# A change to a kernel

A Trainium2 kernel in Tile. Each change is traced through the code before it is run; then its result is given, and at the end why.

## The inputs

From the reference program:

~~~python
kernel_name = 'mk_cond_resid_d1_seqx_r2_324d77'
_drawn_inputs = setup_inputs
def setup_inputs(seed: int=0):
    np.random.seed(seed)
    _w = jnp.asarray
    def _rec_inputs():
        import jax
        import jax.numpy as jnp
        _rk = jax.random.key(seed)
        x = 7.22e-05 + 1 * jax.random.normal(jax.random.fold_in(_rk, 1), (16, 512, 1024), jnp.float32)
        _lenS = 512 - jax.random.randint(jax.random.fold_in(_rk, 7), (16,), 0, max(1, 512 // 4) + 1, jnp.int32)
        _lenS2 = 512 - jax.random.randint(jax.random.fold_in(_rk, 8), (16,), 0, max(1, 512 // 4) + 1, jnp.int32)
        cond_2048 = jax.random.bernoulli(jax.random.fold_in(_rk, 11), 0.5063, (16, 1024)).astype(jnp.float32)
        return (x, cond_2048)
    x, cond_2048 = _rec_inputs()
    def _L0_cond_setup():
        import jax, jax.numpy as jnp
        import numpy as np
        NH = 8
        NEG = -1e+30
        key = jax.random.key(seed)
        k1, k2, k3, k4 = jax.random.split(key, 4)
        B, D, T = (4, 512, 1024)
        x = jax.random.normal(k1, (B, D, T), dtype=jnp.float32)
        mask = jax.random.randint(k2, (B, T), 0, 2).astype(jnp.float32)
        lim = float(np.sqrt(6.0 / (D + D)))
        Wq = jax.random.uniform(k3, (D, D), dtype=jnp.float32, minval=-lim, maxval=lim)
        Wo = jax.random.uniform(k4, (D, D), dtype=jnp.float32, minval=-lim, maxval=lim)
        return {'x': x, 'mask': mask, 'Wq': Wq, 'Wo': Wo}
    _L0_cond_all = _L0_cond_setup()
    _L0_cond_in = {k: v for k, v in _L0_cond_all.items() if k in ('Wq', 'Wo')}
    del _L0_cond_all
    return {'x': x, 'cond_2048': cond_2048, 'L0_cond_Wq': _L0_cond_in['Wq'], 'L0_cond_Wo': _L0_cond_in['Wo']}
def setup_inputs(seed=0):
    import zlib
    import numpy as np
    out = dict(_drawn_inputs(seed))
    spreads = {}
    factors = {}
    for name, (base, spread) in spreads.items():
        noise = np.random.default_rng([zlib.crc32(name.encode()), seed]).standard_normal(out[name].shape)
        drawn = base * np.exp(spread * noise) if base else spread * noise
        out[name] = jnp.asarray(drawn.astype(out[name].dtype))
    for name, factor in factors.items():
        out[name] = (out[name] * factor).astype(out[name].dtype)
    return out
~~~

## The kernel

This version passes the check below. Parts that the changes do not touch are left out, as marked.

~~~python
from contextlib import ExitStack, contextmanager
import numpy as np
import concourse.bacc as bacc
import concourse.bass as bass
import concourse.tile as tile
from concourse import mybir
from concourse.bass_utils import run_bass_kernel_spmd
from concourse.masks import make_identity
F32 = mybir.dt.float32
F32R = mybir.dt.float32r
F16 = mybir.dt.float16
I32 = mybir.dt.int32
AF = mybir.ActivationFunctionType
ALU = mybir.AluOpType
AX = mybir.AxisListType
PS = bass.MemoryType.PSUM
P = 128
D = 512
T = 1024
H = 8
DK = 64
NP = H // 2
DC = D // P
TB = T // P
SCALE = 0.125
NEG = -1.0e30
C = 544
# ... lines 28 to 30 left out
NB = TB + 1
# ... lines 32 to 38 left out
HPO = 300
FIRST = {544: 40, 528: 54, 512: 0}
class Fast:
    def __init__(self, ctx, tc, x, x_nat, mask_t, wq_t, wo_t, out):
        self.tc, self.nc = tc, tc.nc
        self.x, self.x_nat, self.out = x, x_nat, out
        self.B = B = x.shape[0] // T
        self.wide = [512 if b in (0, B - 2, B - 1) else C if b < 5 else 528 for b in range(B)]
        self.kept = [C if b < B - 2 else 512 for b in range(B)]
        pool = lambda name, bufs, **k: ctx.enter_context(tc.tile_pool(name=name, bufs=bufs, **k))
        self.const = pool("const", 1)
        self.one = pool("one", 1)
        self.dram = pool("dram", 8, space=bass.MemoryType.DRAM)
        self.ps_m = pool("ps_m", 2, space=PS)
        self.begun = ExitStack()
# ... lines 54 to 59 stand in the diff
        self.exp, self.pool = [], []
        self.paced, self.beat = False, None
        self.urgent, self.spare = [], []
        self.soon = []
        self.w, self.raw = {}, {}
        self.src = {"q": wq_t, "o": wo_t}
        self.setup(mask_t)
    def sb(self, shape, dt, tag, bufs=1):
        return self.one.tile(shape, dt, tag=tag, bufs=bufs, name=tag)
    def pm(self, shape):
        return self.ps_m.tile(shape, F32, tag="m", name="pm")
    def setup(self, mask_t):
        nc, const = self.nc, self.const
        B = self.B
        fixed = self.fixed = lambda name, shape, dt=F32: const.tile(shape, dt, name=name)
        self.mt = fixed("mt", [P, B, TB])
        nc.sync.dma_start(out=self.mt, in_=mask_t)
        self.tri = fixed("tri", [P, P], F16)
        nc.vector.memset(self.tri, 1.0)
        nc.gpsimd.affine_select(out=self.tri, in_=self.tri, pattern=[[1, P]], compare_op=ALU.is_gt, fill=0.0,
                                base=0, channel_multiplier=-1)
        self.on16 = fixed("on16", [P, P], F16)
        nc.vector.memset(self.on16, 1.0)
        def iota(name, shape, pattern, base=0, mult=0, dt=F32):
            t = fixed(name, shape, dt)
            nc.gpsimd.iota(t, pattern=pattern, base=base, channel_multiplier=mult,
                           allow_small_or_imprecise_dtypes=True)
            return t
        self.tok = iota("tok", [P, TB], [[P, TB]], 0, 1)
        self.kk = iota("kk", [P, NB - 1], [[P, NB - 1]], P, 0)
        self.kk_kept = fixed("kk_kept", [P, NB - 1])
        for k, first in ((0, P), (4, C)):
            nc.gpsimd.iota(self.kk_kept[:, k:k + 4], pattern=[[P, 4]], base=first, channel_multiplier=0,
                           allow_small_or_imprecise_dtypes=True)
        self.ionb = iota("ionb", [P, NB], [[1, NB]], 0, 0)
        self.io128 = iota("io128", [P, P], [[1, P]], 0, 0, F16)
        self.ident = fixed("ident", [P, P])
# ... lines 97 to 99 left out
        self.n = fixed("n", [P, B])
        self.lo = fixed("lo", [P, B, TB], F16)
        self.oht = fixed("oht", [P, B, TB, NB], F16)
        self.hit = fixed("hit", [P, B, 5])
        self.npad = fixed("npad", [P, B])
        self.ok = fixed("ok", [P, B])
        self.cap = fixed("cap", [P, B])
        nc.gpsimd.memset(self.cap, float(C))
        for a in (528, 512):
            nc.gpsimd.memset(self.cap[:, self.wide.index(a, 1):], float(a))
        nc.gpsimd.memset(self.cap[:, 0:1], float(self.wide[0]))
# ... lines 111 to 116 stand in the diff
        self.number = iota("number", [P, B], [[1, B]], 0, 0)
        self.place = iota("place", [P, B], [[1, B]], -1, 0)
        nc.gpsimd.memset(self.place[:, 0:1], float(B - 1))
    def setup2(self):
        nc, fixed = self.nc, self.fixed
        self.quad = fixed("quad", [P, HG])
        nc.vector.tensor_reduce(self.quad, self.ident.rearrange("p (r t) -> p r t", r=HG), AX.X, ALU.add)
        self.xh = fixed("xh", [P, DC, CQ], F16)
        self.xl = fixed("xl", [P, DC, CQ], F16)
        for t in (self.xh, self.xl):
            nc.gpsimd.memset(t[:, :, self.wide[0]:self.wide[0] + 2], 0.0)
        self.rcol = [fixed("rcol%d" % k, [P, P]) for k in range(2)]
        self.smcol = [fixed("smcol%d" % k, [P, P]) for k in range(2)]
        for t in self.rcol + self.smcol:
            nc.gpsimd.memset(t, 0.0)
        self.two = fixed("two", [P, DK], F16)
        nc.vector.tensor_tensor(self.two, self.ident[:, :DK], self.ident[:, DK:], ALU.add)
        self.big = fixed("big", [P, self.B + 2 * DC])
        self.par = fixed("par", [P, 2])
        nc.vector.tensor_tensor(self.par, self.quad[:, 0:2], self.quad[:, 2:4], ALU.add)
        self.low = fixed("low", [P, 1])
        nc.vector.tensor_reduce(self.low, self.ident.rearrange("p (r k t) -> p k r t", r=HG, k=2)[:, 1], AX.XY, ALU.add)
        self.sign = fixed("sign", [P, 1])
        nc.vector.tensor_scalar(self.sign, self.low, -2.0, 1.0, ALU.mult, ALU.add)
    def load(self, name, c, half=None, after=None):
        if name not in self.w:
            self.w[name] = tuple(self.fixed("w" + name + k, [P, DC, D], F16) for k in "hl")
        cols = slice(0, D) if half is None else slice(half * D // 2, (half + 1) * D // 2)
        raw = self.sb([P, D], F32, *(("xa", 13) if name == "q" else ("xi", 8)))[:, cols]
        self.once(self.nc.sync.dma_start(out=raw, in_=self.src[name][c * P:(c + 1) * P, cols]), after)
        self.raw[name, c, half] = raw, cols
    def split(self, name, c, half=None):
        nc = self.nc
        raw, cols = self.raw[name, c, half]
        hi, lo = (w[:, c, cols] for w in self.w[name])
        nc.scalar.activation(hi, raw, AF.Copy, scale=SW)
        def rest():
            nc.vector.scalar_tensor_tensor(lo, raw, SW, hi, ALU.mult, ALU.subtract)
        return rest
    def order(self):
        nc, B = self.nc, self.B
        mh = self.given16
        nc.vector.tensor_scalar(mh, self.mt, 0.5, None, ALU.is_gt)
# ... lines 160 to 167 stand in the diff
    def placed(self, b0, b1):
        B, n = self.B, b1 - b0
        at = self.sb([P, n, B], F16, "c", 4)
        self.nc.vector.tensor_tensor(at, self.rank.unsqueeze(1).broadcast_to([P, n, B]),
                                     self.place[:, b0:b1].unsqueeze(2).broadcast_to([P, n, B]), ALU.is_equal)
        return at
    def permute(self, b0, b1):
        nc, B, n = self.nc, self.B, b1 - b0
        at, mh = self.placed(b0, b1), self.given16
        each = self.sb([P, n, TB, B], F16, "hl", 2)
        nc.vector.tensor_tensor(each, at.unsqueeze(2).broadcast_to([P, n, TB, B]),
                                mh.rearrange("p b j -> p j b").unsqueeze(1).broadcast_to([P, n, TB, B]), ALU.mult)
        with nc.allow_low_precision(reason="one of the terms is 0 or 1, the others are 0"):
            nc.vector.tensor_reduce(self.act16[:, b0:b1], each, AX.X, ALU.add)
    def sources(self, b0, b1):
        nc, B, n = self.nc, self.B, b1 - b0
        base = self.base[:, b0:b1]
        who = self.placed(b0, b1)
        nc.vector.tensor_tensor(who, who, self.number.unsqueeze(1).broadcast_to([P, n, B]), ALU.mult)
        nc.vector.tensor_reduce(base, who, AX.X, ALU.add)
        nc.vector.tensor_copy(self.first_row[:, b0:b1], base[0:1, :])
        nc.vector.tensor_scalar(base, base, float(T), None, ALU.mult)
    def active(self, b0, b1):
        mh = self.act16[:, b0:b1]
        self.act = mh, mh
    def slots(self, b0, b1):
        nc = self.nc
        B = b1 - b0
        NC = B * TB
        bs = slice(b0, b1)
        n = self.n[:, bs]
        mb, mh = self.act
        pr = self.pm([P, B, TB])
        nc.tensor.matmul(pr, lhsT=self.tri, rhs=mh, start=True, stop=False)
        for s in range(1, TB):
            nc.tensor.matmul(pr[:, :, s:], lhsT=self.on16, rhs=mh[:, :, :TB - s], start=False, stop=(s == TB - 1))
        pn = self.pm([P, B])
        for j in range(TB):
            self.pe = nc.tensor.matmul(pn, lhsT=self.on16, rhs=mh[:, :, j], start=(j == 0), stop=(j == TB - 1)).ins
        nc.vector.tensor_copy(n, pn)
        base = self.sb([P, B, TB], F32, "sc", 3)
        nc.vector.tensor_tensor(base, self.tok.unsqueeze(1).broadcast_to([P, B, TB]), pr, ALU.subtract)
        nc.vector.tensor_tensor(base, base, n.unsqueeze(2).broadcast_to([P, B, TB]), ALU.add)
        slot = self.sb([P, NC], F32, "sc", 3)
        s3 = slot.rearrange("p (b j) -> p b j", j=TB)
        nc.vector.tensor_tensor(s3, pr, base, ALU.subtract)
        nc.vector.tensor_tensor(s3, s3, mb, ALU.mult)
        nc.vector.tensor_tensor(s3, s3, base, ALU.add)
        far = self.sb([P, NC], F32, "tmp", 2)
        kept = self.kept[b0]
        nc.vector.tensor_scalar(far, slot, float(kept), float(5 * P - kept), ALU.is_ge, ALU.mult)
        nc.vector.tensor_tensor(slot, slot, far, ALU.add)
        ge = self.sb([P, NC, NB - 1], F16, "c", 4)
        nc.vector.tensor_tensor(ge, slot.unsqueeze(2).broadcast_to([P, NC, NB - 1]),
                                self.kk.unsqueeze(1).broadcast_to([P, NC, NB - 1]), ALU.is_ge)
        hi = self.sb([P, NC], F32, "tmp", 2)
        nc.vector.tensor_reduce(hi, ge, AX.X, ALU.add)
        nc.vector.scalar_tensor_tensor(self.lo[:, bs].rearrange("p b j -> p (b j)"), hi, -float(P), slot, ALU.mult, ALU.add)
        oh = self.sb([P, NC, NB], F16, "c", 4)
        nc.vector.tensor_tensor(oh, hi.unsqueeze(2).broadcast_to([P, NC, NB]),
                                self.ionb.unsqueeze(1).broadcast_to([P, NC, NB]), ALU.is_equal)
        for b in range(B):
            nc.vector.tensor_tensor(self.oht[:, b0 + b], oh[:, b * TB:(b + 1) * TB, :],
                                    self.tok.unsqueeze(2).broadcast_to([P, TB, NB]), ALU.mult)
    def slots_of(self, b):
# ... lines 233 to 240 stand in the diff
        nc.vector.tensor_tensor(put, self.tok, free, ALU.mult)
        pn = self.pm([P, 1])
        for j in range(TB):
            nc.tensor.matmul(pn, lhsT=self.on16, rhs=mb[:, j:j + 1], start=(j == 0), stop=(j == TB - 1))
        pr = self.pm([P, TB])
        nc.tensor.matmul(pr, lhsT=self.tri, rhs=mb, start=True, stop=False)
        for s in range(1, TB):
# ... lines 248 to 263 stand in the diff
    def facts_sums(self, b0, b1):
        nc = self.nc
        B = b1 - b0
        bs = slice(b0, b1)
        n, ok = self.n[:, bs], self.ok[:, bs]
        nc.vector.tensor_tensor(self.hit[:, bs], self.slot5.unsqueeze(1).broadcast_to([P, B, 5]),
                                n.unsqueeze(2).broadcast_to([P, B, 5]), ALU.is_lt)
        nc.vector.tensor_tensor(self.npad[:, bs], self.cap[:, bs], n, ALU.subtract)
        t = self.sb([P, B], F32, "sc", 3)
        nc.vector.tensor_scalar(ok, n, float(NMIN), None, ALU.is_ge)
        nc.vector.tensor_tensor(t, n, self.cap[:, bs], ALU.is_le)
        nc.vector.tensor_tensor(ok, ok, t, ALU.mult)
        mb = self.sb([P, B, TB], F32, "sc", 3)
        nc.vector.tensor_scalar(mb, self.mt[:, bs], 0.5, None, ALU.is_gt)
        nc.vector.tensor_tensor(mb, self.mt[:, bs], mb, ALU.is_equal)
        e = self.sb([P, B], F32, "sc", 3)
        nc.vector.tensor_reduce(e, mb, AX.X, ALU.add)
        eh = self.sb([P, B], F16, "eh")
        nc.vector.tensor_copy(eh, e)
        self.whole_masks = eh
    def facts_end(self, b0, b1):
        nc = self.nc
        B = b1 - b0
        ok = self.ok[:, b0:b1]
        t = self.sb([P, B], F32, "sc", 3)
        pe = self.pm([P, B])
        nc.tensor.matmul(pe, lhsT=self.on16, rhs=self.whole_masks, start=True, stop=True)
        nc.vector.tensor_scalar(t, pe, float(T), None, ALU.is_equal)
        nc.vector.tensor_tensor(ok, ok, t, ALU.mult)
    def hot(self, b):
        nc = self.nc
        ol = self.st[b]["ol"] = self.sb([P, TB, P], F16, "tmp", 2)
        lo = self.lo[:, b]
        nc.vector.tensor_tensor(ol, self.io128.unsqueeze(1).broadcast_to([P, TB, P]),
                                lo.unsqueeze(2).broadcast_to([P, TB, P]), ALU.is_equal)
    def index(self, b):
        nc = self.nc
        s = self.st[b]
        ol = s["ol"]
        pi = self.spot(NB)
        for j in range(TB):
            self.pe = self.spotted(nc.tensor.matmul(pi, lhsT=ol[:, j, :], rhs=self.oht[:, b, j, :], start=(j == 0), stop=(j == TB - 1))).ins
        s["idx"] = self.sb([P, NB], I32, "idx", 7)
        base = self.base[:, b:b + 1]
        i = s["at"] = nc.vector.tensor_scalar(s["idx"], pi, base, None, ALU.add).ins
        self.spot_reads += [i] * self.spots
        with self.behind(i):
            group = self.group[b]
            if b == group[-1] and self.kept[b] > 512:
                s["tails"] = self.sb([P, 1], I32, "tails", 3)
                for k, o in enumerate(group):
                    nc.vector.tensor_copy(s["tails"][k * CT:(k + 1) * CT], self.st[o]["idx"][:CT, 4:5])
            s["hr"] = self.sb([P, C - NMIN], F32, "hr", 2)
            A = s["A"] = self.wide[b]
            s["hr"] = s["hr"][:, :A - NMIN]
            nc.vector.tensor_scalar(s["hr"], self.row[:, :A - NMIN], self.n[:, b:b + 1], None, ALU.is_lt)
            s["nh"] = self.sb([P, C - NMIN], F32, "nh", 3)[:, :A - NMIN]
            nc.vector.tensor_scalar(s["nh"], self.row[:, :A - NMIN], self.n[:, b:b + 1], None, ALU.is_ge)
    @contextmanager
    def behind(self, *ins):
        with ExitStack() as st:
            for i in ins:
                st.enter_context(self.tc.issue_after(i))
            yield
    def once(self, dma, after):
        if after is not None:
            self.tc.add_manual_dep(dma.ins, after.name,
                                   mybir.DependencyInfo(mybir.DependencyClass.Sync, mybir.DependencyReason.DATA),
                                   reason="other transfers come first")
    def warm(self, n):
        t = self.ps_w.tile([P, 4, P], F32, tag="av", name="warm")
        with self.behind(self.pe):
            for _ in range(n):
                i = self.nc.tensor.matmul(t, lhsT=self.on16, rhs=self.on16.unsqueeze(1).broadcast_to([P, 4, P]), start=True, stop=True).ins
        self.pe = i
# ... lines 339 to 344 left out
    def needs(self, i, *others):
        for o in others:
            self.tc.add_manual_dep(i, o.name, mybir.DependencyInfo(mybir.DependencyClass.Sync, mybir.DependencyReason.DATA),
                                   reason="the same banks")
    def other_banks(self, i, *others):
        for o in others:
            self.tc.declare_no_dep(i, o, reason="other banks")
    def post(self, transfer, before=None, urgent=True):
# ... lines 353 to 388 left out
            s["xt"] = self.rows(s["idx"][:s["A"] - 512, 4:5], self.sb([P, D], F32, "xt"))
# ... lines 390 to 395 left out
    def load_half(self, b, k, after=None):
# ... lines 397 to 411 left out
        with self.behind(self.last_hl), self.nc.allow_low_precision(reason="float32"):
            self.nc.vector.tensor_reduce(s["ms2"][:, c:c + 1], s["xm"][c], AX.X, ALU.add)
    def load_all(self, b, c, after=None):
# ... lines 415 to 422 left out
        with self.tc.high_priority(offset=HPO):
# ... lines 424 to 439 left out
    def ranges(self):
        nc, B = self.nc, self.B
# ... lines 442 to 446 left out
        least = self.sb([P, 1], F32, "okl")
# ... lines 448 to 450 left out
    def xt(self, b, k):
        nc, s = self.nc, self.st[b]
        A = s["A"]
        n = P if k < 4 else A - 512
        if n:
            x = s["xa"][k] if k < 4 else s["xt"]
            if b == 0:
                pt = self.ps_0.tile([P, 2, D], F32, tag="s", name="pss")[:, 0, :DC * n].rearrange("p (c n) -> p c n", c=DC)
            else:
                pt = self.pm([P, DC, n])
            for c in range(DC):
                self.pe = nc.tensor.transpose(pt[:, c, :], x[:n, c * P:(c + 1) * P], self.ident[:n, :n]).ins
            self.last_xt = self.pe
            self.xsplit((slice(None), slice(None), slice(k * P, k * P + n)), pt)
            self.last_xs = self.xs
        if k == 4 and b:
            if b == 1 or b > 2 and A < self.wide[b - 1] and b not in self.extra:
                at = A + (b > 1)
                for t in (self.xh, self.xl):
                    nc.gpsimd.memset(t[:, :, at:at + 1], 0.0)
            for o, col in [(o, A + 1) for o in [self.extra.get(b)] if o is not None] + [(b, A)] * (b not in self.extra.values()):
                ms = self.sb([P, DC], F32, "ms", 2)
                m = self.st[o]["ms2"].rearrange("p (c h) -> p c h", h=2)
                if b == 1:
                    nc.vector.tensor_tensor(ms, m[:, :, 0], m[:, :, 1], ALU.add)
                nc.vector.tensor_scalar(ms, ms if b == 1 else self.st[o]["ms2"][:, :DC], SX / T, None, ALU.mult)
                self.xsplit((slice(None), slice(None), col), ms, True)
    def query(self, b, e, g):
        nc, s = self.nc, self.st[b]
        if e == 0 and g == 0:
            s["q"] = self.sb([P, DC, CQ], F32, "q")
        A = s["A"]
        cols = slice(0, A // 2) if g == 0 else slice(A // 2, A + 2)
        pq = self.pm([P, A // 2 + 2])[:, :cols.stop - cols.start]
        wh, wl = self.w["q"]
        k = 0
        for c in range(DC):
            for w, xx in ((wh, self.xh), (wh, self.xl), (wl, self.xh)):
                self.beat = nc.tensor.matmul(pq, lhsT=w[:, c, e * P:(e + 1) * P], rhs=xx[:, c, cols],
                                             start=(k == 0), stop=(k == 3 * DC - 1)).ins
                k += 1
        with self.tc.high_priority(offset=HPO):
            nc.scalar.activation(s["q"][:, e, cols], pq, AF.Copy, scale=1.0 / (SX * SW))
        if g:
            q = s["q"][:, e, NMIN:A]
            nc.vector.tensor_tensor(q, q, s["hr"], ALU.mult)
            if b in self.extra:
                o = self.st[self.extra[b]]
                if e == 0:
                    o["mq"] = self.sb([P, DC], F32, "mq", 5)
                nc.vector.tensor_scalar(o["mq"][:, e:e + 1], s["q"][:, e, A + 1:A + 2], SX, None, ALU.mult)
                o["mqs"] = e + 1
    def qsplit(self, b, e):
        nc, s = self.nc, self.st[b]
        A = s["A"]
        q = s["q"][:, e, :A]
        full = self.sb([P, 3, C], F16, "hl", 2)
        hl = full[:, :, :A]
# ... lines 509 to 511 left out
        S = C if A > 512 else A
        if A < S:
            nc.vector.tensor_copy(full[:, :, A:], full[:, :, 512:A])
            hl = full
        xx = self.sb([P, 4, C], F16, "xx", 5)[:, :, :S]
        def spread():
            lo, up = slice(0, DK), slice(DK, P)
# ... lines 519 to 526 left out
        sq = self.sb([P, H, DK], F32, "tmp", 2)[:, :v.shape[1]]
# ... lines 528 to 534 left out
    def value(self, b, e):
        nc, s = self.nc, self.st[b]
        if e == 0:
            s["sd"] = self.sb([P, DC, H], F32, "sd")
        pv = self.pm([P, 4, P])
        for k in range(4):
            if b == 0:
                nc.tensor.transpose(pv[:, k, :], s["q"][:, e, k * P:(k + 1) * P], self.ident)
            else:
                for h in range(2):
                    nc.tensor.matmul(pv[:, k, h * DK:(h + 1) * DK], lhsT=s["xx"][e][:, 2 * h, k * P:(k + 1) * P],
                                     rhs=self.two, start=True, stop=True)
        v = self.sb([P, 4, P], F32, "v", 6)
        with self.tc.high_priority(offset=HPO):
            nc.scalar.copy(v, pv)
        s["v"].append(v)
        self.squares(v.rearrange("p k (h d) -> p (k h) d", h=2), s["sd"][:, e, :], e < 2 if b == 0 else e == 0, b == 0)
# ... lines 552 to 566 left out
        v = self.sb([P, HG, DK], F32, "tmp", 2)
# ... lines 568 to 596 left out
        with self.tc.high_priority(offset=HPO):
# ... lines 598 to 607 left out
        with self.tc.high_priority(offset=HPO):
# ... lines 609 to 629 left out
    def tail_scores(self, b, p):
        nc, s = self.nc, self.st[b]
        A = s["A"]
        CH = A // 2
        if True:
            pt = self.ps[:, 0:2]
            for a in range(2):
                for g in range(2):
                    for r in range(HG):
                        xx, k = s["xx"][2 * p + r // 2], r % 2
                        self.beat = nc.tensor.matmul(pt[r * CT:(r + 1) * CT, g, :CH], lhsT=xx[:, 2 * k, 512:C],
                                                     rhs=xx[:, 2 * k + a, g * CH:(g + 1) * CH],
                                                     start=(a == 0), stop=(a == 1)).ins
                        self.other_banks(self.beat, self.left[0], self.left[3])
            t = self.sb([P, C], F32, "p", 12)[:, :A]
            self.left.append(nc.scalar.activation(t.rearrange("p (g c) -> p g c", g=2), pt[:, :, :CH], AF.Exp,
                                                  bias=s["nm"][p][:, HG:], scale=SCALE, accum_out=s["zt"][:, p:p + 1]).ins)
            hi = self.sb([P, C], F32R, "c", 4)[:, :A]
            lo = t.bitcast(F32R)
            nc.vector.tensor_copy(hi, t)
            nc.vector.tensor_tensor(lo, t, hi.bitcast(F32), ALU.subtract)
            def spread():
                s["pt"] = self.sb([P, 2, C], F32R, "pt")[:, :, :A]
                half = slice(0, DK), slice(DK, P)
                for k in range(2):
                    nc.sync.dma_start(out=s["pt"][half[k], k, :].bitcast(F32), in_=hi[half[k]].bitcast(F32))
                    nc.sync.dma_start(out=s["pt"][half[1 - k], k, :].bitcast(F32), in_=lo[half[k]].bitcast(F32))
            self.later(spread)
    def scores(self, b, p, u):
        nc, s = self.nc, self.st[b]
        A = s["A"]
# ... lines 661 to 665 left out
        first = FIRST[A]
        places = [(k, 2 * u + i, first + (2 * k + i) * A) for k in range(2) for i in range(2)]
        last = []
        out = self.context_out
        calls, lanes = [], ([], [])
        for j, (k, i, at) in enumerate(places):
# ... lines 672 to 674 left out
            for c0, c1 in zip(cuts, cuts[1:]):
                cols = slice(c0 - at, c1 - at)
                calls.append((c0, c1, xx[:, 2 * k, rows], xx[:, 2 * k + 1, cols]))
                if j == 1 and c0 == 1024:
                    calls.append((c0, c1, xx[:, 2 * k, rows], xx[:, 2 * k, cols]))
                else:
# ... lines 681 to 690 stand in the diff
            if out and banks[n] < 4:
                self.other_banks(m.ins, out)
# ... lines 693 to 712 stand in the diff
        A = s["A"]
        CH = A // 2
        ps = s["p"].pop(p)
        pav = self.ps[:, 4:6, 240:240 + CH]
        first = []
        exps = self.left if after else []
        for g in (1, 0):
            cols = slice(g * CH, (g + 1) * CH)
            for i in range(3, -1, -1):
                for k in (1, 0):
# ... lines 723 to 731 stand in the diff
    def attend_tail(self):
        b, p, pav, exps = self.pend
        exps = exps and self.left
        nc, s = self.nc, self.st[b]
        A = s["A"]
        CH = A // 2
        for g in (1, 0):
            for k in range(2 if A == C else 1 if A > 512 else 0):
                with self.tc.high_priority(offset=HPO):
                    mm = nc.tensor.matmul(pav[:, g], lhsT=s["vt"][p // 2][:, k, p % 2 * 2:p % 2 * 2 + 2, :],
                                          rhs=s["pt"][:, p % 2, g * CH:(g + 1) * CH], start=False, stop=(k == 1 or A < C))
# ... lines 743 to 749 stand in the diff
        self.recip_rows(b, p)
    def recip_sums(self, b, p):
        nc, s = self.nc, self.st[b]
        hs, g = slice(2 * p, 2 * p + 2), p // 2
        corr = s["corr"][g]
        r = self.rcol[p % 2][:, :10]
        m = r.rearrange("p (h k) -> p h k", k=5)
        nc.vector.tensor_tensor(m[:, :, :4], s["z"][:, hs, :],
                                corr[:, p % 2 * 2:p % 2 * 2 + 2].unsqueeze(2).broadcast_to([P, 2, 4]), ALU.subtract)
# ... lines 759 to 765 left out
        nc.vector.tensor_tensor(m, m, self.hit[:, b, :].unsqueeze(1).broadcast_to([P, 2, 5]), ALU.mult)
    def recip_rows(self, b, p):
# ... lines 768 to 774 left out
        with self.tc.high_priority(offset=HPO):
            self.recip = nc.vector.tensor_copy(rr, pt[:10]).ins
# ... lines 777 to 779 left out
        A = s["A"]
        rb = self.sb([P, C], F32, "rb", 2)[:, :A]
        for k in range(2):
            nc.sync.dma_start(out=rb[k * DK:(k + 1) * DK, :], in_=rd[5 * k:5 * k + 5, :].rearrange("k t -> (k t)")[:A]
                              .unsqueeze(0).broadcast_to([DK, A]))
        s.setdefault("rb", {})[p] = rb
    def norm_part(self, b, p, cols):
# ... lines 787 to 790 left out
        if n < cols.stop:
            t = s["c"][p][:, n:cols.stop]
            nc.vector.scalar_tensor_tensor(t, s["nh"][:, n - NMIN:cols.stop - NMIN], s["mq"][:, p:p + 1], t, ALU.mult, ALU.add)
# ... lines 794 to 796 left out
    def norm(self, b, p):
# ... lines 798 to 801 left out
        if p == 0:
            s["ch"] = self.sb([P, NP, 512], F16, "ch", 2) if b < self.B - 1 else self.xh[:, :, :512]
            s["cl"] = self.sb([P, NP, 512], F16, "cl", 2) if b < self.B - 1 else self.xl[:, :, :512]
# ... lines 805 to 814 left out
        A = s["A"]
# ... lines 816 to 827 left out
    def product(self, ch, cl, cols, po=None, es=range(DC)):
# ... lines 829 to 832 left out
        for e in es:
            for k, (a, w) in enumerate(((ch, wh), (ch, wl), (cl, wh))):
                mm = nc.tensor.matmul(po[:cols.stop - cols.start], lhsT=a[:, e, cols], rhs=w[:, e, :],
# ... lines 836 to 844 left out
        with self.tc.high_priority(offset=HPO):
# ... lines 846 to 862 left out
        us = self.sb([P, D], F32, "tmp", 2)
# ... lines 864 to 874 left out
    def rest(self, b, j):
        s = self.st[b]
        def add():
# ... lines 878 to 896 left out
    def last(self, b):
# ... lines 898 to 917 left out
        half = s["A"] // 2
        self.norm_part(b, 3, slice(0, half))
# ... lines 920 to 922 left out
        self.norm_part(b, 3, slice(half, 2 * half))
# ... lines 924 to 927 left out
    def run(self, flag):
        B = self.B
        L = lambda f, *a: lambda: f(*a)
        S = [(p, i) for p in range(NP) for i in range(4)]
# ... lines 932 to 934 left out
        def xt(n):
            return [(0.45, L(self.xt, n, c)) for c in range(4)] + [(0.25, L(self.xt, n, 4))]
        def query(n, e, g):
            u = [(1.37, L(self.query, n, e, g))]
            return u + [(0, L(self.qsplit, n, e))] if g else u
        def value(n, e):
            return [(0.45, L(self.value, n, e))]
# ... lines 942 to 952 left out
        for i, e in enumerate(ends):
            g = list(range(ends[i - 1] + 1 if i else 0, e + 1))
            for k, b in enumerate(g):
# ... lines 956 to 960 left out
        assert sorted(sum(self.told.values(), [])) == list(range(B)) and sum(rests.values(), []) == list(range(B))
        for b in range(2):
            self.start(b)
        for c in range(DC):
            self.load("q", c, 0)
        for c in range(DC):
            self.load("q", c, 1)
        halves = [self.split("q", c, h) for h in range(2) for c in range(DC)]
        wide = []
        def wide_high(c):
            with self.behind(*self.exp):
# ... lines 972 to 998 stand in the diff
            with self.behind(self.pe):
                self.xt(0, k)
            self.warm(2)
# ... lines 1002 to 1010 stand in the diff
            with self.behind(self.last_hl):
                wide[c]()
        def range_w(name, c):
            with self.behind(self.last_hl):
                self.range_w(name, c)
# ... lines 1016 to 1026 stand in the diff
        with self.behind(self.st[0]["top"]):
            for _, f in query(0, 2, 1)[1:]:
                f()
        first_top = self.st[0]["top"]
        self.begun.close()
        self.ps = self.main()
        def apart(f, *a):
            def run():
                with self.behind(first_top):
# ... lines 1036 to 1040 left out
        if True:
            stack = ExitStack()
            for b in range(B + 1):
# ... lines 1044 to 1050 left out
                free, sums, rows, third, tail, rest = {}, [], [], [], [], []
                if b:
                    sums, rows, third = [(0, L(self.recip_sums, o, 3))], [(0.1, L(self.recip_rows, o, 3))], [(0, L(self.norm, o, 3))]
                if n < B:
                    if b in tails:
                        free[0] = [L(self.late, o, 4)]
                        tail = [(2.6, L(self.project_tail, o))] + [(0, L(self.spread, x)) for x in rests[b] if x in self.told[o]]
                    for x in rests.get(b, []):
                        free.setdefault(0, []).extend(L(self.late, x, j) for j in range(5, 9))
# ... lines 1060 to 1066 left out
                if n < B:
                    q, x, v = (lambda e, g: query(n, e, g)), xt(n), (lambda e: [(0.25, L(self.value, n, e))])
# ... lines 1069 to 1071 left out
                    hot, index = ([(c, L(f, b + 2))] if ahead else [] for f, c in ((self.hot, 0), (self.index, 0.2)))
# ... lines 1073 to 1075 left out
                    if b:
                        pre = [(0, L(f, *g)) for g in new[0] for f in (self.permute, self.active)]
                        post = [(0.3, L(self.slots, *g)) for g in new[0]] + [(0, L(self.facts_sums, *g)) for g in new[1]]
                        end = [(0.1, L(self.facts_end, *g)) for g in new[1]]
                        plan = {(0, 0): sums + x[:2], (0, 1): x[2:4],
                                (3, 0): rows + x[4:] + q(0, 0) + second, (3, 1): pre + q(0, 1) + carry, (4, 0): value(b, 3),
                                (5, 1): vt(b, 1) + pk(b, 1), (6, 0): post,
                                (7, 0): third + q(1, 0) + tp(b, 1), (7, 1): q(1, 1) + P_(0) + bt(b, 1), (8, 0): tc(0) + v(0) + end + rng[:2],
                                (10, 0): tv(0) + tail + q(2, 0), (11, 0): hot + rng[2:] + early,
                                (12, 0): q(2, 1), (12, 1): index + P_(1) + v(1), (13, 0): take[:3],
                                (14, 1): rest + pk(n, 0), (16, 0): P_(2) + take[3:], (16, 1): q(3, 0) + tp(n, 0) + q(3, 1),
                                (17, 0): bt(n, 0) + v(2) + tc(1) + [(0, L(self.means, n))]}
                        carry = P_(3)
                    else:
# ... lines 1090 to 1098 stand in the diff
                                (14, 0): tv(0) + rng[2:] + take[:3], (14, 1): v(1) + q(3, 0) + pk(n, 0),
                                (16, 0): q(3, 1) + tp(n, 0) + take[3:], (16, 1): bt(n, 0),
                                (17, 0): v(2) + tc(1) + [(0, L(self.means, n))]}
                else:
                    places = [("xi", 8), ("xa", 13)]
                    come = [[L(self.late, x, j, *places[k % 2]) for j in range(5, 9)] for k, x in enumerate(rests[b])]
                    leave = [[L(self.rest, x, j) for j in range(5, 9)] for x in rests[b]]
                    free[0] = come[0]
                    for c, l in zip(come[1:] + [[]], leave):
                        free[0] += c + l
                    plan = {(0, 0): sums + [(0, L(self.spread, x)) for x in rests[b]], (1, 1): second, (3, 0): rows + carry + value(b, 3) + pk(b, 1),
                            (7, 0): third + tp(b, 1) + P_(0) + bt(b, 1), (11, 0): P_(1), (13, 0): P_(2), (14, 1): [(0, self.ranges)],
                            (16, 1): P_(3)}
                if b in (1, 2):
# ... lines 1113 to 1119 stand in the diff
                        free.setdefault(c, []).append(L(wide_rest, c))
                if b + 2 < B:
                    if b + 2 not in self.st:
                        self.start(b + 2)
                for k, x in enumerate([x for x in (b + 2, self.extra.get(b + 2)) if x is not None and x < B]):
                    if x > b + 2:
                        self.start(x)
                    elif b + 2 in self.extra.values():
                        continue
                    for c in range(DC):
                        at = 3 * c + k + (0 if b else 4)
                        free.setdefault(at, []).append(L(self.load_all, x, c, None if b else first_top))
                        free.setdefault(at + (2 if b + 2 in self.extra else 4), []).append(L(self.sum_all, x, c, b == 0 and x == 1))
                def fill(st, half):
                    for _, f in plan.get((st, half), []):
                        f()
                for st, (p, i) in enumerate(S):
                    soon, self.soon = self.soon, []
                    for f in soon + free.get(st, []):
                        f()
                    if i is not None and i % 2 == 0:
# ... lines 1141 to 1153 left out
                    if i == 3:
                        todo.append(lambda after=None, b=b, p=p: self.attend(b, p, after))
                        if p < 3:
                            free.setdefault(st + 1, []).append(L(self.recip_sums, b, p))
                            free.setdefault(st + 2, []).append(L(self.recip_rows, b, p))
                            if p < 2:
                                free.setdefault(min(st + 8, N - 1), []).append(L(self.norm, b, p))
# ... lines 1161 to 1163 left out
        self.nc.vector.tensor_reduce(bad, self.ok[0:1, :], AX.X, ALU.add)
        self.nc.vector.tensor_scalar(flag, bad, -1.0, float(B), ALU.mult, ALU.add)
def general_batch(tc, pools, consts, b, x, mask, out):
# ... lines 1167 to 1170 left out
    xt = big.tile([P, TB, D], F32, name="g_xt")
    nc.sync.dma_start(out=xt, in_=x[bs].rearrange("o (j p) d -> p (o j) d", p=P))
    cm = big.tile([P, T], F32, name="g_cm")
    nc.scalar.dma_start(out=cm, in_=mask[bs].broadcast_to([P, T]))
    rm = small.tile([P, TB], F32, name="g_rm")
    with nc.allow_non_contiguous_dma(reason="mask by token"):
# ... lines 1177 to 1260 left out
def attention_kernel(tc, x, x_nat, mask_t, mask, wq_t, wo_t, out):
    nc = tc.nc
    B = x.shape[0] // T
    with tc.tile_pool(name="flag", bufs=1) as fp:
# ... lines 1265 to 1269 left out
        with tc.If(bad > 0):
            first = nc.vector.memset(flag, 0)
            for i in fast.scatters:
                tc.add_manual_dep(first.ins, i.name, mybir.DependencyInfo(mybir.DependencyClass.Sync, mybir.DependencyReason.DATA),
                                  reason="the rows are written again")
            general(tc, x, mask, wq_t, wo_t, out, B)
def arrays_of(x, cond_2048, L0_cond_Wq, L0_cond_Wo):
    B = x.shape[0]
# ... lines 1278 to 1293 left out
    B, d, t = x.shape
    return np.ascontiguousarray(np.transpose(r.results[0]["y_out"].reshape(B, t, d), (0, 2, 1)))
~~~

## The check

Each version is built for the chip and then run in the instruction-level simulator with its race detector on. The run must end, and the outputs must be finite and agree with the reference within bounds. A version can fail by a data race, a semaphore race, a deadlock, NaN or inf, wrong values, a read of memory that it has not written, or a refusal by the build. The simulator fills memory that was never written with NaN and refuses most reads of bytes that still belong to an earlier tile. Tile gives a tile its slot at its first write; tiles of one tag take their slots in the order in which the code first writes them, while other ready work may be reordered; a deadlock over slots is found when the kernel is built.

## Change 1, to the kernel above

~~~diff
--- before.py
+++ after.py
@@ -54,6 +54,7 @@
         self.ps_0 = self.begun.enter_context(tc.tile_pool(name="ps_0", bufs=2, space=PS))
         self.ps_w = self.begun.enter_context(tc.tile_pool(name="ps_w", bufs=1, space=PS))
         self.context_out, self.left, self.read, self.spots, self.spot_reads = None, [], [], False, []
+        self.copied = None
         self.main = lambda: pool("ps_s", 1, space=PS).tile([P, 6, 512], F32, tag="s", name="pss")
         self.st = {}
         self.scatters = []
@@ -111,6 +112,7 @@
         self.given16 = fixed("given16", [P, B, TB], F16)
         self.act16 = fixed("act16", [P, B, TB], F16)
         self.rank = fixed("rank", [P, B])
+        self.least = fixed("least", [P, 1])
         self.base = fixed("base", [P, B])
         self.first_row = fixed("first_row", [1, B], I32)
         self.qt = fixed("qt", [P, 2, HG, CT])
@@ -160,8 +162,17 @@
         pn = self.pm([P, B])
         for j in range(TB):
             nc.tensor.matmul(pn, lhsT=self.on16, rhs=mh[:, :, j], start=(j == 0), stop=(j == TB - 1))
-        key = self.sb([P, B], F32, "sc", 3)
+        key = self.fixed("key", [P, B])
         nc.vector.scalar_tensor_tensor(key, pn, 32.0, self.number, ALU.mult, ALU.add)
+        self.key = key
+        nc.vector.tensor_reduce(self.least, key, AX.X, ALU.min)
+        each = self.sb([P, TB, B], F16, "hl", 2)
+        nc.vector.scalar_tensor_tensor(each, key.unsqueeze(1).broadcast_to([P, TB, B]), self.least,
+                                       mh.rearrange("p b j -> p j b"), ALU.is_equal, ALU.mult)
+        with nc.allow_low_precision(reason="one of the terms is 0 or 1, the others are 0"):
+            nc.vector.tensor_reduce(self.act16[:, 0], each, AX.X, ALU.add)
+    def ranks(self):
+        nc, B, key = self.nc, self.B, self.key
         more = self.sb([P, B, B], F16, "c", 4)
         nc.vector.tensor_tensor(more, key.unsqueeze(1).broadcast_to([P, B, B]), key.unsqueeze(2).broadcast_to([P, B, B]), ALU.is_gt)
         nc.vector.tensor_reduce(self.rank, more, AX.X, ALU.add)
@@ -233,8 +244,8 @@
         nc = self.nc
         n = self.n[:, b:b + 1]
         mb = self.act16[:, b]
-        whole, half = self.sb([P, 7, TB], F32, "c", 4), self.sb([P, TB, 2 * NB], F16, "c", 4)
-        free, sign, put, base, slot, hi, far = (whole[:, k] for k in range(7))
+        whole, half = self.sb([P, 8, TB], F32, "c", 4), self.sb([P, TB, 2 * NB], F16, "c", 4)
+        free, sign, put, base, slot, hi, far, lo = (whole[:, k] for k in range(8))
         ge, oh = half[:, :, :NB - 1], half[:, :, NB:]
         nc.vector.tensor_scalar(free, mb, -1.0, 1.0, ALU.mult, ALU.add)
         nc.vector.tensor_scalar(sign, mb, 2.0, -1.0, ALU.mult, ALU.add)
@@ -248,16 +259,25 @@
             self.pe = nc.tensor.matmul(pr[:, s:], lhsT=self.on16, rhs=mb[:, :TB - s], start=False, stop=(s == TB - 1)).ins
         nc.vector.tensor_copy(n, pn)
         nc.vector.scalar_tensor_tensor(base, free, n, put, ALU.mult, ALU.add)
+        if b == 0:
+            who = self.base[:, 0:1]
+            nc.vector.scalar_tensor_tensor(who, n, -32.0, self.least, ALU.mult, ALU.add)
+            nc.vector.tensor_copy(self.first_row[:, 0:1], who[0:1, :])
+            nc.vector.tensor_scalar(who, who, float(T), None, ALU.mult)
         nc.vector.tensor_tensor(slot, sign, pr, ALU.mult)
         nc.vector.tensor_tensor(slot, slot, base, ALU.add)
         nc.vector.tensor_tensor(ge, slot.unsqueeze(2).broadcast_to([P, TB, NB - 1]),
                                 self.kk_kept.unsqueeze(1).broadcast_to([P, TB, NB - 1]), ALU.is_ge)
         nc.vector.scalar_tensor_tensor(far, ge[:, :, 4], float(5 * P - C), slot, ALU.mult, ALU.add)
         nc.vector.tensor_reduce(hi, ge, AX.X, ALU.add)
-        nc.vector.scalar_tensor_tensor(self.lo[:, b], hi, -float(P), far, ALU.mult, ALU.add)
+        nc.vector.scalar_tensor_tensor(lo, hi, -float(P), far, ALU.mult, ALU.add)
+        ol = self.st[b]["ol"] = self.sb([P, TB, P], F16, "tmp", 2)
         nc.vector.tensor_tensor(oh, hi.unsqueeze(2).broadcast_to([P, TB, NB]),
                                 self.ionb.unsqueeze(1).broadcast_to([P, TB, NB]), ALU.is_equal)
-        nc.vector.tensor_tensor(self.oht[:, b], oh, self.tok.unsqueeze(2).broadcast_to([P, TB, NB]), ALU.mult)
+        for j in range(TB):
+            nc.vector.tensor_scalar(ol[:, j], self.io128, lo[:, j:j + 1], None, ALU.is_equal)
+            if j == 2:
+                nc.vector.tensor_tensor(self.oht[:, b], oh, self.tok.unsqueeze(2).broadcast_to([P, TB, NB]), ALU.mult)
     def facts(self, b0, b1):
         self.facts_sums(b0, b1)
         self.facts_end(b0, b1)
@@ -681,10 +701,10 @@
                     lanes[k].append((c0, c1, h[:, rows], h[:, cols]))
         for j in range(max(map(len, lanes))):
             calls += [l[j] for l in lanes if j < len(l)]
-        opening = b == 0 and p == 0 and u == 0
-        if opening:
+        alone = b == 0
+        if alone and p == 0 and u == 0:
             calls.sort(key=lambda c: c[0] // (2 * A))
-        banks = [c[0] // 512 for c in calls]
+        banks, mms = [c[0] // 512 for c in calls], []
         for n, (c0, c1, w, x) in enumerate(calls):
             with self.behind(*last), self.tc.high_priority(offset=HPO if n else 0):
                 m = nc.tensor.matmul(flat[:, c0:c1], lhsT=w, rhs=x, start=banks[n] not in banks[:n], stop=banks[n] not in banks[n + 1:])
@@ -693,20 +713,31 @@
             elif out and banks[n] not in banks[:n]:
                 self.needs(m.ins, out)
             self.other_banks(m.ins, *self.spot_reads)
-            if n == 0 and self.left:
+            if alone and self.left:
+                own = (1, 2, 3, 0)[banks[n]]
+                if banks[n] not in banks[:n]:
+                    self.needs(m.ins, self.left[own])
+                self.other_banks(m.ins, *(e for k, e in enumerate(self.left) if k != own))
+            elif n == 0 and self.left:
                 self.needs(m.ins, *self.left)
             last = [m.ins]
+            mms.append(m.ins)
         self.beat = last[0]
         self.left, self.context_out = [], None
+        done = sorted(range(4), key=lambda j: len(banks) - banks[::-1].index(j)) if alone else (3, 0, 1, 2)
         ps = {}
-        for j in (0, 1, 2, 3) if opening else (3, 0, 1, 2):
+        for j in done:
             k, i, at = places[j]
             t = self.sb([P, C], F32, "p", 12)[:, :A]
             e = nc.scalar.activation(t, flat[:, at:at + A], AF.Exp, bias=s["nm"][p // 2][:, p % 2 * 2 + k:p % 2 * 2 + k + 1],
                                      scale=SCALE, accum_out=s["z"][:, 2 * p + k, i:i + 1]).ins
             self.exp = [e]
             self.left.append(e)
+            if alone:
+                self.other_banks(e, *(m for m, bank in zip(mms, banks) if bank != j))
             ps[k, i] = t
+        if alone:
+            self.left = [self.left[done.index(j)] for j in (3, 0, 1, 2)]
         s.setdefault("p", {}).setdefault(p, {}).update(ps)
     def attend(self, b, p, after=None):
         nc, s = self.nc, self.st[b]
@@ -723,9 +754,11 @@
                     with self.behind(*(first or ([after] if after else []))), self.tc.high_priority(offset=HPO):
                         mm = nc.tensor.matmul(pav[k * DK:(k + 1) * DK, g], lhsT=s["v"][p][:, i, k * DK:(k + 1) * DK],
                                               rhs=ps[k, i][:, cols], start=(i == 3), stop=(i == 0 and A == 512))
-                    self.other_banks(mm.ins, *exps[1 - g:])
-                    if g == 0 and i == 3:
+                    self.other_banks(mm.ins, *exps[(1 - g) * (A > 512):])
+                    if g == 0 and i == 3 and A > 512:
                         self.needs(mm.ins, *exps[:1])
+                    if i == 3 and A == 512 and self.copied:
+                        self.needs(mm.ins, self.copied)
                     first = first or [mm.ins]
         self.pend = b, p, pav, exps
         self.spot_reads = []
@@ -743,7 +776,7 @@
                 self.other_banks(mm.ins, *exps[1 - g:])
         c = self.sb([P, C], F32, "c", 4)
         with self.tc.high_priority(offset=HPO):
-            self.context_out = nc.scalar.copy(c[:, :A].rearrange("p (g c) -> p g c", g=2), pav).ins
+            self.copied = self.context_out = nc.scalar.copy(c[:, :A].rearrange("p (g c) -> p g c", g=2), pav).ins
         s["c"].append(c)
     def recip(self, b, p):
         self.recip_sums(b, p)
@@ -972,27 +1005,16 @@
                 wide.append(self.split("o", c))
         with self.tc.high_priority(offset=HPO):
             self.order()
-            self.permute(0, 1)
-            self.active(0, 1)
-            self.sources(0, 2)
             self.slots_of(0)
-            self.hot(0)
-        self.warm(6)
+        self.warm(5)
         self.index(0)
         for j in range(4):
             self.gather(0, j)
-        self.warm(5)
+        self.warm(13)
         with self.behind(self.st[0]["at"], self.pe):
-            with self.tc.high_priority(offset=HPO):
-                self.permute(1, 2)
-                self.active(1, 2)
-                self.slots_of(1)
             for f in halves:
                 f()
-            with self.tc.high_priority(offset=HPO):
-                self.sources(2, B)
             self.setup2()
-        self.warm(13)
         for i in range(DC):
             self.load_half(0, i)
         for k in range(3):
@@ -1002,9 +1024,14 @@
             if k == 2:
                 for i in range(DC, 2 * DC):
                     self.load_half(0, i, self.pe)
+        def slots1():
+            with self.behind(self.last_xs):
+                self.ranks()
+                self.permute(1, 2)
+                self.slots_of(1)
+                self.sources(1, B)
         def index1():
             with self.behind(self.last_xs):
-                self.hot(1)
                 self.index(1)
         g1 = [(0, L(self.gather, 1, j)) for j in range(5)]
         def wide_rest(c):
@@ -1016,11 +1043,11 @@
         def shift0():
             with self.tc.high_priority(offset=HPO):
                 self.shift(0, 0)
-        first = query(0, 0, 0) + xt(0)[3:] + [(0, L(self.facts, 0, 2))] + query(0, 1, 0) + query(0, 0, 1)
+        first = query(0, 0, 0) + xt(0)[3:] + query(0, 1, 0) + [(0, slots1)] + query(0, 0, 1)
         sums0 = [(0, L(self.sum_half, 0, k)) for k in range(2 * DC)]
         split1 = query(0, 1, 1)[1:]
-        first += [(0, index1)] + sums0[:4] + value(0, 0) + g1[:1] + query(0, 1, 1)[:1] + g1[1:2]
-        first += value(0, 1) + split1 + sums0[4:] + query(0, 2, 0) + g1[2:3] + query(0, 2, 1)[:1] + g1[3:4]
+        first += sums0[:4] + value(0, 0) + query(0, 1, 1)[:1] + [(0, index1), (0, L(self.facts, 0, 2))]
+        first += value(0, 1) + split1 + sums0[4:] + query(0, 2, 0) + query(0, 2, 1)[:1]
         first += [(0, shift0)]
         for _, f in first:
             f()
@@ -1090,9 +1117,9 @@
                         pre = [(0, L(f, *g)) for g in new[0] for f in (self.permute, self.active)]
                         post = [(0.3, L(self.slots, *g)) for g in new[0]]
                         rng0 = [(0, apart(self.range_x, 0, c)) for c in range(DC)]
-                        plan = {(0, 0): g1[4:] + query(0, 3, 0) + value(0, 2) + rng0,
+                        plan = {(0, 0): g1 + query(0, 3, 0) + value(0, 2) + rng0,
                                 (3, 0): query(0, 3, 1) + x[:1] + value(0, 3) + pk(b, 1),
-                                (5, 0): x[1:3], (5, 1): x[3:],
+                                (5, 0): x[1:4], (5, 1): x[4:],
                                 (7, 0): tp(b, 1) + q(0, 0) + bt(b, 1) + q(0, 1), (8, 1): pre + q(1, 0),
                                 (9, 1): post, (11, 0): hot + q(1, 1),
                                 (12, 0): tc(0) + v(0) + rng[:2] + q(2, 0), (13, 0): index + q(2, 1),
@@ -1113,7 +1140,7 @@
                     plan[12, 1] += [(0, L(range_w, " oq"[b], c)) for c in range(DC)]
                 if b == 0:
                     for c in range(DC):
-                        free.setdefault(2, []).append(L(self.load, "o", c))
+                        free.setdefault(4, []).append(L(self.load, "o", c, None, first_top))
                         free.setdefault((9, 10, 16, 17)[c], []).append(L(wide_high, c))
                 if b == 1:
                     for c in range(DC):
~~~

### Trace

1. Hunks in order.
   - `self.copied = None`: new attribute.
   - `least` [P,1] F32 in `const`.
   - `order`: `key` moves from tag `sc` to `const`; `act16[:, 0]` is now formed from the minimum key through an `hl` tile; the rank part becomes `ranks`.
   - `slots_of`: `whole` grows to 8 rows; batch 0 computes `base` and `first_row`; `ol` (tag `tmp`) is built here.
   - `scores`: for b == 0, per-bank waits and dropped edges; `done` order; `left` reordered.
   - `attend`: the dropped edges and the `needs` now depend on `A`; wait on `copied`.
   - `attend_tail`: sets `copied`.
   - `run`: start-up reordered, `slots1` added, `hot` gone for 0 and 1, `facts` later, `g1` moved to (0,0), `load("o")` from free[2] to free[4].

2. Does the new selection pick the same batch for place 0? `rank` counts greater keys, and `place[0]` is B-1 = 15, the rank of the smallest key. `least` is that minimum. Keys are 32·n + number, at most 32·1024+15 = 32783, exact in fp32 and unique. `each` is (key == least)·mh, shape [P,TB,B], and its reduction over X gives [P,TB] for `act16[:, 0]`. The reduction into F16 stands under `allow_low_precision`. Operands are SBUF with an F32 [P,1] scalar, which the Trainium skill permits on VectorE (page on VectorE). This agrees with the old permutation.

3. Is `who` the batch number? `n`·(-32) + `least` = number, and `n` is copied from `pn` four lines above. `first_row[:, 0:1]` is taken before the multiplication by T, as in `sources`. `index(0)` then reads `base[:, 0:1]`. Columns 1 to 15 come from `sources(1, B)` in `slots1`, after `ranks` wrote `rank`; `permute(1, 2)` also comes after `ranks`. `index1` is issued later in `first`. No printed reader precedes its writer.

4. Is `ol` whole before use? Eight `tensor_scalar` writes j = 0..7 fill [P,8,128]; `lo` stays F32 inside `whole`; `oht` is written at j == 2 after `oh`. For slot ≥ 544, far = slot+96 and hi ≥ 5, so the offsets agree with the former `lo`. `start(0)` and `start(1)` precede, so `self.st[b]` exists. `self.lo[:, 0:2]` loses its writer, and `hot` is printed only for `b + 2` ≥ 2. Between `ol` of batch 1 and `index(1)` the printed code allocates one `tmp`, `sq` of `value(0, 0)`; with two slots, the following `sq` waits at most for work issued ahead of it. No cycle shows.

5. Start-up order. `last_xs` is set by `xt(0, k)` before `slots1`. `slots_of` sets `self.pe` before `warm(5)`. `facts(0, 2)` follows both `slots_of` calls, so it reads written `n`. `load("o", c, None, first_top)` fits `load(name, c, half, after)`; it still precedes `wide_high` at 9 and is registered before `load_all` at 4, so that relative order is kept. With `x[:1]` at (3,0), `x[1:4]` at (5,0) and `x[4:]` at (5,1) still cover all five pieces, after `g1` at (0,0).

6. Scores for b == 0: A = 512 and `FIRST[512]` = 0, so places 0..3 start at 0, 512, 1024 and 1536: place j is bank j. After the call `left` is [exp3, exp0, exp1, exp2]. `own = (1, 2, 3, 0)[bank]` maps bank 0 to exp0, 1 to exp1, 2 to exp2 and 3 to exp3. Each first matmul of a bank waits for its own reader, and only the other banks' edges are dropped. The exps drop only matmuls with `bank != j`. On the first trip `left` is empty; on the last one the same mapping holds. `done` sorts by the last position of each bank, a legal ACT order. This closes.

7. `attend` for batch 0. `pav = self.ps[:, 4:6, 240:240 + CH]`, CH = 256: g = 0 writes bank 4, g = 1 bank 5. New line: `exps[(1 - g) * (A > 512):]`. With A = 512 the slice starts at 0, so every exp in `left` loses its edge for both g, and `needs(mm.ins, *exps[:1])` is skipped. Are all those exps in banks 0 to 3? For `left` made by batch 0, yes (step 6).

8. But `A` is the width of the attended batch, while `exps = self.left` belongs to the scores issued latest. Can these differ? `todo.append(lambda after=None, b=b, p=p: ...)` defers `attend` at i == 3, and `after` makes it follow newer scores. For p < 3 the next scores are batch 0's. For p = 3 the next are those of batch 1, `scores(1, 0, 0)`. The plan places pair 3's work in the following batch: `recip_sums(o, 3)` at (0,0), `recip_rows` at (3,0), `norm(o, 3)` at (7,0), the last being st+8 counted from the final step, as for other pairs. Where `todo` is emptied is left out; these lines point to a carry across batches.

9. Numbers for that trip: `wide[1]` = 544, `FIRST[544]` = 40. Place 3 starts at 40 + 3·544 = 1672 and ends at 2216, so exp3 reads bank 3 and columns 0 to 167 of bank 4. For b = 1, `done` is (3, 0, 1, 2), so `left[0]` is exp3. The g = 0 matmuls of `attend(0, 3)` write columns 240 to 495 of the same bank 4. The old code kept that edge (`exps[1:]`) and added `needs`; the new code declares exp3 "other banks" and adds no wait.

10. Does another wait order them? `needs(mm.ins, self.copied)` names the copy of the previous attend, which reads bank 4 before `scores(1, 0, 0)` writes it, so ahead of exp3 on ACT. The operands `ps[k, i]` are batch 0's exps, older too. `behind(after)` is an edge on PE only. `attend_tail` runs no matmul for A = 512. No printed wait makes PE follow exp3. The Trainium skill's PSUM page says a TensorE write and a ScalarE read of one bank × quadrant collide even at disjoint columns.

11. The later switch: batch B-2 (512) is followed by B-1 (512), so all its exps stay in banks 0 to 3, and batch B-3 has A = 528 and keeps its guard. Only the change from batch 0 to batch 1 is exposed.

12. The arithmetic, slots and start-up order close. The dropped edge between exp3 of batch 1 and the bank 4 matmuls of `attend(0, 3)` does not, given that pair 3's attend crosses the batch border, which the unprinted flush decides. The forecast is an unordered bank 4 access reported by the race detector.

Verdict before the run: it fails with a data race (chance of passing: 33 in 100).

### Result

The version failed with a data race.

~~~text
PsumBankConflict: PSUM bank conflict (core 0): PE WRITE(pss_615) and the earlier Activation READ(pss_615) both use PSUM bank 6, partitions 64-95, and nothing orders them: the earlier instruction is Activation instruction #101 and engine PE is only synchronized with Activation instructions through #98.
Prior Instruction I-1395 : ACT Activation wait:S[PE_49]>=512 out=[dt.float32@p_1394_set:[[544, 128], [1, 544]], dt.float32@z_1376_set+5:[[32, 128], [1, 1]]] in=[dt.float32@pss_615_set+1672:[[3072, 128], [1, 544]], dt.float32@nm_1335_set+1:[[5, 128], [1, 1]], 0.125, 0] func=ActivationFunctionType.Exp  update:S[Activation_49]++1
Current Instruction I-1428 :  PE Matmult out=[dt.float32@pss_615_set+198896:[[3072, 64], [1, 256]]] in=[dt.float32@p_1300_set:[[544, 128], [1, 256]], dt.float32@v_731_set+448:[[512, 128], [1, 64]]] start_tensor_calc=True stop_tensor_calc=False tile_size=(128, 64) tile_position=(0, 64) 
~~~

## Trying a fix

Steps 9 and 10 found it: the read at pss+1672, 544 wide, is batch 1's exp3; PE's write at 198896 is partition 64, column 2288, tile bank 4. A repair must restore exp3's guard according to the scoring batch's width, not only the attended batch's `A`.

~~~diff
--- before.py
+++ after.py
@@ -725,4 +725,5 @@
         self.beat = last[0]
         self.left, self.context_out = [], None
+        self.over = A > 512
         done = sorted(range(4), key=lambda j: len(banks) - banks[::-1].index(j)) if alone else (3, 0, 1, 2)
         ps = {}
@@ -748,4 +749,5 @@
         first = []
         exps = self.left if after else []
+        guard = A > 512 or self.over
         for g in (1, 0):
             cols = slice(g * CH, (g + 1) * CH)
@@ -755,6 +757,6 @@
                         mm = nc.tensor.matmul(pav[k * DK:(k + 1) * DK, g], lhsT=s["v"][p][:, i, k * DK:(k + 1) * DK],
                                               rhs=ps[k, i][:, cols], start=(i == 3), stop=(i == 0 and A == 512))
-                    self.other_banks(mm.ins, *exps[(1 - g) * (A > 512):])
-                    if g == 0 and i == 3 and A > 512:
+                    self.other_banks(mm.ins, *exps[(1 - g) * guard:])
+                    if g == 0 and i == 3 and guard:
                         self.needs(mm.ins, *exps[:1])
                     if i == 3 and A == 512 and self.copied:
~~~

For `attend(0, 3)` after `scores(1, 0, 0)`, `guard` is true: the g = 0 matmuls keep the edge to exp3 and wait for it, as before the change. With batch 0's own exps the drop stands. The wait for `copied` remains, and exp3 depends only on earlier score matmuls, so no cycle appears. No tile or space is added. The remaining risk is a later fault, in the left-out flush or the new start-up order, that the first one hid. Chance of passing: 80 in 100.

The patched version passed the check.

The run confirms that the wait for exp3 closes the conflict and that nothing behind it fails; the patched version was not run on a chip. The patch cures the fault. It brings the edge and the wait back at that border only. `A > 512` also keeps the guard of a wide batch before a 512-wide one, where the banks do not need it. In the forecast, "only earlier score matmuls" is too narrow: the Exp also reads `s["nm"]` and needs a slot of tag `p`.

## Why change 1 failed

The deciding rule is from the message and the Trainium skill's PSUM page: two engines on one bank and quadrant must be ordered, even at disjoint columns. Before the change the g = 0 matmuls kept their edge and their wait whatever the widths, so the border between batches was covered too. On a chip an overlap would raise `PSUM_COLLISION` and corrupt data; not run.

The trace in hindsight. The forecast was right. Steps 8 to 10 decided it, and they hold: the width tested belongs to the attended batch, place 3 of the 544-wide scores reaches the bank that g = 0 writes, and no other wait orders the two. Step 8 rested on the left-out emptying of `todo`; the message settles that the attend of pair 3 follows newer scores. The other doubts, the new selection, the early `ol` and the per-bank waits in `scores`, stand unchanged in the patched version, which passed the check.

To carry over. When a declared absence of dependency is made conditional on a tile width, check that the width decides the banks of both instructions that the edge joins, here the Exp as well as the matmul, and work out their banks at the border where a batch of one width meets a batch of another.
